# A change to a kernel

A Trainium2 kernel in raw Bass. Each change is traced through the code before it is run; then its result is given, and at the end why.

## The inputs

From the reference program:

~~~python
kernel_name = 'mk_flamingo_gated_d1_seqx_r4_f73c15'
~~~

The reference program's inputs, by name, type and shape:

~~~text
x: float32 [64, 128, 256]
ctx_768: float32 [64, 128, 192]
g_xattn: float32 [1]
g_ffn: float32 [1]
L0_xattn_wq: float32 [256, 256]
L0_xattn_bq: float32 [256]
L0_xattn_wk: float32 [192, 256]
L0_xattn_bk: float32 [256]
L0_xattn_wv: float32 [192, 256]
L0_xattn_bv: float32 [256]
L0_xattn_wo: float32 [256, 256]
L0_xattn_bo: float32 [256]
L0_ffn_router_w: float32 [32, 256]
L0_ffn_router_b: float32 [32]
L0_ffn_weights1: float32 [32, 256, 64]
L0_ffn_bias1: float32 [32, 64]
L0_ffn_weights2: float32 [32, 64, 256]
L0_ffn_bias2: float32 [32, 256]
~~~

## The kernel

This version passes the check below. Parts that the changes do not touch are left out, as marked.

~~~python
import concourse.bass as bass
from concourse import mybir
from concourse.alu_op_type import AluOpType as ALU
from contextlib import ExitStack
F32, F16, BF16 = mybir.dt.float32, mybir.dt.float16, mybir.dt.bfloat16
U32, I32 = mybir.dt.uint32, mybir.dt.int32
ACT = mybir.ActivationFunctionType
X = mybir.AxisListType.X
P = 128
BATCHES, D, DC = 64, 256, 192
HEADS, DH = 16, 16
E, H = 32, 64
# ... lines 13 to 15 left out
TOKENS = BATCHES * P
# ... lines 17 to 20 left out
CH = 4
# ... lines 22 to 27 left out
ROW = D + 4
REGION = TOKENS + 2 * P
PADS = (E // 2) * REGION
ROWS = PADS + P
TILES_PAD = P
TILES = TOKENS // P + E
PACK = 4
NG = 8
NT = 16
PAIRS = TILES // 2
NOBODY = 1 << 20
PADS_AT = 8
SLICE = E // GROUPS
class Group:
    def __init__(self, off):
        self.off = off
        self.par, self.tri = off % 2, off % 3
    def plus(self, d):
        return Group(self.off + d)
    def real(self):
        return 0 <= self.off < GROUPS
    def count(self, per, k=0):
        return self.off * per + k
    def halved(self, per, k=0):
        return (self.off // 2) * per + k
    def thirds(self, per, k=0):
        return (self.off // 3) * per + k
def wait(eng, sem, value):
    if isinstance(value, int) and value <= 0:
        return
    eng.wait_ge(sem, value)
def build(nc, x, ctx_t, g2, wq, bq, wk, bk, wv, bv, wo, bo, rw, rb, w1, b1, w2, b2, out):
    es = ExitStack()
    with es:
        def sb(name, shape, dt=F32):
            return es.enter_context(nc.sbuf_tensor(name, shape, dt))
        def pb(name):
            return es.enter_context(nc.psum_tensor(name, [P, 512], F32))
        def sem(name):
            return es.enter_context(nc.semaphore(name))
        q_image = nc.dram_tensor("q_image", [2, KT, 2, DH, HP, GT], F16, kind="Internal").ap()
        k_image = nc.dram_tensor("k_image", [2, KT, 2, DH, HP, GT], F16, kind="Internal").ap()
        rows = nc.dram_tensor("expert_rows", [ROWS, ROW], F32, kind="Internal").ap()
        ident = sb("ident", [P, P])
        tri = sb("tri", [P, P], BF16)
        ones = sb("ones", [P, P], BF16)
# ... lines 74 to 77 left out
        sign_e = sb("sign_e", [P, E])
        base_e = sb("base_e", [P, E])
        run = sb("run", [P, E])
# ... lines 81 to 98 left out
        pad = sb("pad", [P, ROW])
# ... lines 100 to 136 left out
        lg = sb("lg", [P, GB, E])
# ... lines 138 to 140 left out
        hot = sb("hot", [P, GB, E])
        hots = sb("hots", [P, GB, E], BF16)
        posn = sb("posn", [P, GB, E])
        pos = sb("pos", [P, GB])
        posi = sb("posi", [P, GB], U32)
        ids = sb("ids", [P, GB], I32)
        cnt = sb("cnt", [P, E])
        til = sb("til", [P, E])
        end = sb("end", [P, E])
        zero_e = sb("zero_e", [P, E])
        zero_ids = sb("zero_ids", [P, GB], I32)
        eps_c = sb("eps_c", [P, GB])
        minus = sb("minus", [P, GB])
        group_c = sb("group_c", [P, GB], I32)
        carry_p = sb("carry_p", [P, 8])
        carry_v = sb("carry_v", [P, 4])
        jcol = sb("jcol", [P, 1])
        iota_e = sb("iota_e", [P, E])
# ... lines 159 to 169 stand in the diff
        yr = xn2[:].rearrange("p (a u) n -> p a u n", a=2)
        ido = posn[:].rearrange("p b e -> p (b e)")[:, 0:NG].bitcast(U32)
        yo = [buf[:, 2 * u:2 * u + 2, :] for buf in (xin, xn) for u in range(2)]
        gn = (yin_flat.rearrange("p (a u n) -> p a u n", a=2, u=2),
              xres[:].rearrange("p (a u) n -> p a u n", a=2))
        gx = qs[:].rearrange("p a k t -> p (a k t)").rearrange("p (g a u k t) -> p g a u k t", g=2, a=2, u=2, k=KT)
        hs = ks[:].rearrange("p a k t -> p (a k t)")[:, 0:4 * P].rearrange("p (g u t) -> p g u t", g=2, u=2)
        S = [pb("S0"), pb("S1")]
        ST = [pb("ST0"), pb("ST1")]
        AV = [pb("AV0"), pb("AV1")]
        M = [pb("M0"), pb("M1")]
        names = """consts w_in w_in2 w_in3 bqk_in w_raw8 w_hi w_lo g_in tanh_done bias_in bv_wide bvwo_ready
        gb_a gb_done row_in pool_set av_set b2_w b2_hi b2_lo
        ln1_st ln1_mv ln1_sm xn_done y_hi y_t xt_ready xt_hi xt_lo q_ready q_hi q_lo k_ready k_hi k_lo
        v_ready v_done
        s_ready s_max mt_ready m_done st_ready exp_done av_ready av_out o_ready nrm_r nrm_done at_ready
# ... lines 186 to 192 stand in the diff
        y_in = [sem("y_in0"), sem("y_in1")]
        xr_in = [sem("xr_in0"), sem("xr_in1")]
        ew_in = sem("ew_in")
        q_out = sem("q_out")
        k_out = sem("k_out")
        stk = [sem("stk0"), sem("stk1"), sem("stk2")]
# ... lines 199 to 205 stand in the diff
        Q_AT = {4: 0, 5: 1}
        K_AT = {7: 0, 8: 1}
        ROUTE_AT = 3
        RANKS_AT = 11
        X2_AT = {12: 1, 14: 0}
        block = es.enter_context(nc.Block())
# ... lines 212 to 223 stand in the diff
        def tiles_schedule(fstep, lead):
            def pairs(p):
                def get(d):
                    j = p + d
                    return (j, j % 2, j % (NG // 2), j // (NG // 2)) if 0 <= j < PAIRS else None
                return get
            for p in range(-lead, PAIRS + 3):
                fstep(pairs(p))
        @block.sync
        def _(sp):
            def load_x(a):
                if not a.real():
                    return
                wait(sp, s_["xn_done"], a.count(1))
                sp.dma_start(xin[:, :, :],
                             x[a.count(GB):a.count(GB, GB), :, :].rearrange("b p n -> p b n")).then_inc(x_in[a.par], 16)
                wait(sp, s_["y_hi"], a.count(3))
# ... lines 241 to 245 left out
            sp.dma_start(wraw2[:, 0:2, :], wv.rearrange("(t p) n -> p t n", p=P)).then_inc(s_["w_in2"], 16)
            sp.dma_start(bvc[:, :], bv).then_inc(s_["bias_in"], 16)
            sp.dma_start(bo_b[:, :], bo.partition_broadcast(P)).then_inc(s_["bias_in"], 16)
            sp.dma_start(b2raw[:, 1, :], b1).then_inc(s_["bias_in"], 16)
            sp.dma_start(b2raw[:, 0, :], b2).then_inc(s_["bias_in"], 16)
            sp.dma_start(rw_raw[:, :, :], rw.rearrange("(t p) n -> p t n", p=P)).then_inc(s_["bias_in"], 16)
            sp.dma_start(rb_b[:, :], rb.partition_broadcast(P)).then_inc(s_["bias_in"], 16)
            sp.dma_start(wraw2[:, 2:4, :], wo.rearrange("(t p) n -> p t n", p=P)).then_inc(s_["w_in3"], 16)
            sp.wait_ge(s_["pool_set"], 1)
            sp.dma_start(rows[PADS:PADS + P, :], pad[:, :]).then_inc(pad_out, 16)
            for buf in range(3):
                for t in range(KT):
                    sp.dma_start(kstk[64 * t + STACK:64 * t + STACK + 1, buf, :, :],
                                 ms_row[:].unsqueeze(1).to_broadcast([1, HP, GT])).then_inc(s_["row_in"], 16)
            sp.wait_ge(s_["row_in"], 16 * 6)
            def send_max(n1):
                if n1.real():
                    wait(sp, s_["m_done"], n1.count(1, 1))
# ... lines 264 to 269 stand in the diff
                    load_x(s.plus(4))
                if a.real():
                    for t in range(KT):
                        wait(sp, s_["q_hi"], a.count(2, t + 1))
                        sp.dma_start(q_image[a.par, t, 1].rearrange("d j n -> j d n"), qs[:, 0, t, :]
                                     ).then_inc(q_out, 16)
                    for t in range(KT):
                        wait(sp, s_["q_lo"], a.count(2, t + 1))
                        sp.dma_start(q_image[a.par, t, 0].rearrange("d j n -> j d n"), qs[:, 1, t, :]
                                     ).then_inc(q_out, 16)
                    for t in range(KT):
                        wait(sp, s_["k_hi"], a.count(2, t + 1))
                        sp.dma_start(k_image[a.par, t, 0].rearrange("d j n -> j d n"), ks[:, 0, t, :]
                                     ).then_inc(k_out, 16)
                    for t in range(KT):
                        wait(sp, s_["k_lo"], a.count(2, t + 1))
                        sp.dma_start(k_image[a.par, t, 1].rearrange("d j n -> j d n"), ks[:, 1, t, :]
                                     ).then_inc(k_out, 16)
                if p.real():
                    wait(sp, s_["ew_r8"], p.count(2))
                    wait(sp, s_["ew_lo"], p.count(2))
                    sp.dma_start(w1r[:, :], w1[:, p.count(SLICE * KT * H):p.count(SLICE * KT * H, SLICE * KT * H)]).then_inc(ew_in, 16)
                    sp.dma_start(w2r[:, :], w2[:, p.count(SLICE * D):p.count(SLICE * D, SLICE * D)]).then_inc(ew_in, 16)
                send_max(n1)
                if a.real():
                    def stack(dst, src, first):
                        for t in range(KT):
                            rows_of = 64 * t
                            sp.dma_start(dst[rows_of:rows_of + DH], src[t, first]).then_inc(stk[a.tri], 16)
                            sp.dma_start(dst[rows_of + DH:rows_of + 3 * DH], src[t].rearrange("a d j n -> (a d) j n")
                                         ).then_inc(stk[a.tri], 16)
                    if g.real():
                        wait(sp, s_["st_ready"], g.count(CHUNKS, CHUNKS))
                    wait(sp, q_out, a.count(64, 64))
                    stack(qstk[:, a.tri, :, :], q_image[a.par], 1)
                    wait(sp, k_out, a.count(64, 64))
                    stack(kstk[:, a.tri, :, :], k_image[a.par], 0)
                if n1.real():
# ... lines 308 to 323 stand in the diff
                    for t in range(m, m + NG // 2):
# ... lines 325 to 335 stand in the diff
        @block.gpsimd
        def _(pool):
            g_ = nc.gpsimd
            def carry(site):
                return g_.tensor_tensor(carry_p[:, site:site + 1], zero_e[:, 0:1], zero_e[:, 0:1], ALU.add)
            g_.memset(ident[:], 0.0)
            g_.memset(tri[:], 1.0)
            g_.memset(ones[:], 1.0)
            g_.memset(ones16[:], 1.0)
            g_.memset(half[:], -0.5)
            g_.memset(zero_e[:], 0.0)
            g_.memset(eps_c[:], EPS)
            g_.memset(minus[:], -1.0)
            g_.memset(group_c[:], GT)
            g_.memset(zero_ids[:], 0)
            g_.memset(hots[:], 0.0)
            g_.iota(rank_e[:], pattern=[[-1, E]], base=E, channel_multiplier=0, allow_small_or_imprecise_dtypes=True)
            g_.iota(iota_e[:], pattern=[[1, E]], base=0, channel_multiplier=0, allow_small_or_imprecise_dtypes=True)
            g_.iota(jcol[:], pattern=[[0, 1]], base=0, channel_multiplier=1, allow_small_or_imprecise_dtypes=True)
            g_.iota(ids[:], pattern=[[P, GB]], base=-GT, channel_multiplier=1)
            g_.iota(base_e[:].rearrange("p (i o) -> p i o", o=2), pattern=[[REGION, E // 2], [REGION - 1, 2]],
                    base=0, channel_multiplier=0, allow_small_or_imprecise_dtypes=True)
            g_.iota(sign_e[:].rearrange("p (i o) -> p i o", o=2), pattern=[[0, E // 2], [-2, 2]],
                    base=1, channel_multiplier=0, allow_small_or_imprecise_dtypes=True)
            g_.memset(ms_row[:], MS)
            for n in range(PACK):
                g_.memset(places[:, :, n:n + 1], float(E ** n))
            g_.memset(v[:], 1.0)
            g_.memset(x2[:, :, :, D + 3:D + 4], 0.0)
            g_.memset(pad[:], 0.0).then_inc(s_["consts"], 1)
            pool.wait_ge(s_["consts"], 1)
            g_.memset(pad[:, D + 2:D + 3].bitcast(U32), NOBODY)
            g_.tensor_copy(run[:], base_e[:])
            g_.affine_select(out=tri[:], in_=tri[:], compare_op=ALU.is_gt, fill=0.0, base=0,
                             pattern=[[1, P]], channel_multiplier=-1)
            g_.affine_select(out=ident[:], in_=ident[:], compare_op=ALU.not_equal, fill=1.0, base=0,
                             pattern=[[1, P]], channel_multiplier=-1).then_inc(s_["pool_set"], 1)
            pool.wait_ge(s_["pool_set"], 1)
            def norm_scale(mv, st, ve, rs, nm, shift, k0):
                link = s_[st]
                g_.tensor_tensor(ve, mv[:, :, 1], eps_c[:], ALU.add).then_inc(link, 1)
# ... lines 377 to 379 left out
                g_.tensor_tensor(nm, mv[:, :, 0], rs, ALU.mult).then_inc(link, 1)
                wait(pool, link, k0(3))
                g_.tensor_tensor(shift, nm, minus[:], ALU.mult).then_inc(link, 1)
                wait(pool, link, k0(4))
            def step(s):
                nxt, a, n1, g, f, r = s.plus(4), s.plus(3), s.plus(1), s, s.plus(-1), s.plus(-2)
                if a.real():
# ... lines 387 to 390 left out
                    g_.tensor_tensor(ys[:, 0, :], yin[:, 0, :], zeros, ALU.add).then_inc(s_["y_t"], 1)
                    g_.tensor_tensor(ys[:, 2, :], yin[:, 1, :], zeros, ALU.add).then_inc(s_["y_t"], 1)
                    wait(pool, s_["y_t"], a.count(2, 2))
                    g_.tensor_tensor(ys[:, 1, :], yin[:, 0, :], ys[:, 0, :], ALU.subtract).then_inc(s_["y_hi"], 1)
# ... lines 395 to 398 left out
                    g_.tensor_tensor(ys[H:P, 2, :], yin[H:P, 1, :], ys[H:P, 2, :], ALU.subtract).then_inc(s_["y_hi"], 2)
                    wait(pool, s_["y_hi"], a.count(3, 3))
                if n1.real():
                    wait(pool, s_["ew_hi"], n1.count(2, 2))
                    o1, c1 = n1.count(SLICE * KT * P), SLICE * KT * P
                    g_.tensor_tensor(w1s[:, 1, o1:o1 + c1].rearrange("p (c u n) -> p c u n", u=2, n=H),
                                     w1r[:].rearrange("p (c n) -> p c n", n=H).unsqueeze(2).to_broadcast([P, SLICE * KT, 2, H]),
                                     w1s[:, 0, o1:o1 + c1].rearrange("p (c u n) -> p c u n", u=2, n=H),
                                     ALU.subtract).then_inc(s_["ew_lo"], 1)
                    o2, c2 = n1.count(SLICE * D), SLICE * D
                    g_.tensor_tensor(w2s[:, 1, o2:o2 + c2], w2r[:], w2s[:, 0, o2:o2 + c2],
                                     ALU.subtract).then_inc(s_["ew_lo"], 1)
                if f.real():
                    wait(pool, s_["ln2_mv"], f.count(GB, GB))
                    wait(pool, s_["ids_done"], f.count(2))
                    g_.tensor_tensor(ids[:], ids[:], group_c[:], ALU.add).then_inc(s_["ids_done"], 1)
                    norm_scale(mv2, "ln2_sm", ve2[:], x2[:, f.par, :, D], nm2[:], x2[:, f.par, :, D + 1], lambda k: f.count(4, k))
                    wait(pool, s_["ids_done"], f.count(2, 1))
                    g_.tensor_tensor(x2[:, f.par, :, D + 2].bitcast(I32), ids[:], zero_ids[:], ALU.add).then_inc(s_["ids_done"], 1)
                    wait(pool, s_["x2t_ready"], f.count(2))
                    carry(4 + s.par)
                    for b in range(GB):
                        last = g_.tensor_scalar(xn2[:, b, :], x2[:, f.par, b, 0:D], x2[:, f.par, b, D:D + 1],
                                                x2[:, f.par, b, D + 1:D + 2], ALU.mult, ALU.add)
                    last.then_inc(s_["xn2_done"], 1)
                if g.real():
                    wait(pool, xr_in[g.par], g.halved(16, 16))
                    if g.off == 0:
                        pool.wait_ge(s_["gb_done"], 1)
                    g_.tensor_tensor(xres[:, :, :], xres[:, :, :],
# ... lines 429 to 434 stand in the diff
                                              in_=x2[:, r.par, b, :], in_offset=None).then_inc(scat[r.par], 16)
                if nxt.real():
                    wait(pool, s_["ln1_mv"], nxt.count(GB, GB))
                    norm_scale(mv1, "ln1_sm", ve1[:], rs1[:], nm1[:], ve1[:], lambda k: nxt.count(4, k))
                    wait(pool, s_["xt_ready"], nxt.count(2))
                    carry(s.par)
                    for b in range(GB):
                        last = g_.tensor_scalar(xn[:, b, :], xin[:, b, :], rs1[:, b:b + 1], ve1[:, b:b + 1],
                                                ALU.mult, ALU.add)
                    last.then_inc(s_["xn_done"], 1)
            schedule(step)
            def two_tiles(n, lap):
                wait(pool, s_["f_carry"], lap * (NG // 2) + (n // 2 + 1))
                wait(pool, s_["f_out"], lap * (NG // 2) + (n // 2 + 1))
                carry(6).then_inc(s_["f_carry"], 1)
                for m in (n, n + 1):
                    g_.indirect_dma_start(out=out, out_offset=bass.IndirectOffsetOnAxis(ap=ido[:, m:m + 1], axis=0),
                                          in_=yo[m // 2][:, m % 2, :], in_offset=None, bounds_check=TOKENS - 1, oob_is_err=False
                                          ).then_inc(t_out[m], 16)
            carry(7).then_inc(s_["f_carry"], 1)
            for lap in range(TILES // NG):
                for n in range(0, NG, 2):
                    two_tiles(n, lap)
        @block.scalar
        def _(act):
# ... lines 460 to 507 left out
            def max_row(n1):
# ... lines 509 to 512 left out
                a_.activation(mrow[:, :], M[1][0:HEADS, :], ACT.Copy, scale=-1.0 / MS).then_inc(s_["m_done"], 1)
# ... lines 514 to 523 left out
            def xt_hi(a, t):
                act.wait_ge(s_["xt_ready"], a.count(2, t + 1))
                wait(act, s_["y_ready"], a.count(2, -6))
                a_.copy(xt[:, 0, t, :], M[t][:]).then_inc(s_["xt_hi"], 1)
            def q_hi(a, t):
                act.wait_ge(s_["q_ready"], a.count(2, t + 1))
                wait(act, q_out, a.count(64))
                a_.activation(qs[:, 0, t, :], M[t][:], ACT.Identity, bias=bqk8[:, 0, t:t + 1]).then_inc(s_["q_hi"], 1)
            def k_hi(a, t):
                act.wait_ge(s_["k_ready"], a.count(2, t + 1))
                wait(act, k_out, a.count(64))
                a_.activation(ks[:, 0, t, :], M[t][:], ACT.Identity, bias=bqk8[:, 1, t:t + 1]).then_inc(s_["k_hi"], 1)
            def x2_whole(a, f, n, t):
# ... lines 537 to 540 left out
                a_.copy(x2t[:, 0, t, :], M[t][:]).then_inc(s_["x2t_hi"], 1)
            def step(s):
# ... lines 543 to 561 left out
                    if a.real():
                        act.wait_ge(s_["q_ready"], a.count(2, 2))
                    if f.real():
                        act.wait_ge(s_["lg_ready"], f.count(1, 1))
                    for t in range(KT):
                        act.wait_ge(s_["at_ready"], g.count(2, t + 1))
                        a_.copy(at[:, 0, t, :], S[t][:]).then_inc(s_["at_hi"], 1)
                if a.real():
                    for t in range(2):
                        act.wait_ge(s_["v_ready"], a.count(2, t + 1))
                        wait(act, s_["av_ready"], a.count(CHUNKS, -2 * CHUNKS))
                        heads = 2 * HEADS * VW
                        vv = v[:, a.tri, t * heads:t * heads + heads].rearrange("p (h d) -> p h d", d=VW)[:, :, 0:DH]
                        a_.activation(vv, ST[t][:].rearrange("p (h d) -> p h d", d=DH), ACT.Copy,
                                      scale=1.0 / WS).then_inc(s_["v_done"], 1)
                if s.off == -3:
                    late_weights()
                if p.real():
# ... lines 580 to 589 stand in the diff
                wait(act, s_["f_t"], j + (-3))
                a_.activation(gn[j // 2 % 2][:, i, 1, :], gt[lap % 2][:, 2 * m + 1, 0:D], ACT.Identity,
                              bias=gt[lap % 2][:, 2 * m + 1, D + 1:D + 2], scale=gt[lap % 2][:, 2 * m + 1, D:D + 1]
                              ).then_inc(s_["f_norm1"], 1)
            def moved_hi(p):
                j, i, m, lap = p
                act.wait_ge(s_["f_t"], j + 1)
                wait(act, s_["f_h"], j + (-1))
                a_.copy(gx[:, i, 0, :, :, :], S[i][:].rearrange("p (u k t) -> p u k t", u=2, k=KT)).then_inc(s_["f_hi"], 1)
            def hidden_hi(p):
                j, i, m, lap = p
                act.wait_ge(s_["f_h"], j + 1)
                wait(act, s_["f_y"], j + (-1))
                a_.activation(hs[:, i, :, :], ST[i][:, 0:2 * P].rearrange("p (u t) -> p u t", u=2), ACT.Relu
                              ).then_inc(s_["f_hs"], 1)
            def relu_out(p):
                j, i, m, lap = p
                act.wait_ge(s_["f_y"], j + 1)
                wait(act, s_["f_out"], j + (-1))
# ... lines 609 to 617 left out
        def _(dve):
# ... lines 619 to 623 left out
            def early_weights():
                dve.wait_ge(s_["w_hi"], 2)
                v_.tensor_tensor(wq_s[:, 1, :, :], wraw[:, 0:2, :], wq_s[:, 0, :, :], ALU.subtract).then_inc(s_["w_lo"], 1)
                v_.tensor_tensor(wk_s[:, 1, :, :], wraw[:, 2:4, :], wk_s[:, 0, :, :], ALU.subtract).then_inc(s_["w_lo"], 1)
                dve.wait_ge(s_["w_hi"], 4)
                v_.tensor_tensor(wv_s[:, 1, :, :], wraw2[:, 0:2, :], wv_s[:, 0, :, :], ALU.subtract).then_inc(s_["w_lo"], 1)
                dve.wait_ge(s_["pool_set"], 1)
            def late_weights():
                dve.wait_ge(s_["b2_hi"], 2)
                for n in (E, 3 * E):
                    v_.tensor_tensor(b2hl[n:n + E, :, :], b2raw[n:n + E, :, :], b2hl[n:n + E, :, :], ALU.subtract).then_inc(s_["b2_lo"], 1)
                v_.tensor_tensor(etmp[:, 0:2, :], ident[:, 0:2 * E].rearrange("p (a e) -> p a e", e=E),
                                 ident[:, 2 * E:4 * E].rearrange("p (a e) -> p a e", e=E), ALU.add).then_inc(s_["b2_lo"], 1)
                dve.wait_ge(s_["b2_lo"], 3)
                v_.tensor_tensor(pick16[:], etmp[:, 0, :], etmp[:, 1, :], ALU.add).then_inc(s_["b2_lo"], 1)
                v_.tensor_tensor(rw_s[:, 1, :, :], rw_raw[:], rw_s[:, 0, :, :], ALU.subtract).then_inc(s_["w_lo"], 1)
                dve.wait_ge(s_["bvwo_ready"], 1)
                v_.tensor_tensor(gbias[:], AV[0][:, 0:D], bo_b[:], ALU.add).then_inc(s_["gb_a"], 1)
                dve.wait_ge(s_["gb_a"], 1)
                dve.wait_ge(s_["tanh_done"], 1)
                v_.tensor_scalar(gbias[:], gbias[:], tg[:, 0:1], None, ALU.mult).then_inc(s_["gb_done"], 1)
                dve.wait_ge(s_["w_hi"], 7)
                v_.tensor_tensor(wo_s[:, 1, :, :], wraw2[:, 2:4, :], wo_s[:, 0, :, :], ALU.subtract).then_inc(s_["w_lo"], 1)
# ... lines 647 to 666 left out
            def rank_post(r, n):
                link = s_["rk_link"]
                if n == 0:
                    dve.wait_ge(s_["rk_ready"], r.count(1, 1))
                    v_.tensor_tensor(posn[:], M[0][:, 0:GB * E].rearrange("p (b e) -> p b e", b=GB),
                                     run[:].unsqueeze(1).to_broadcast([P, GB, E]), ALU.add).then_inc(link, 1)
                    dve.wait_ge(link, r.count(3, 1))
                    v_.tensor_tensor(run[:], M[0][:, GB * E:GB * E + E], run[:], ALU.add).then_inc(s_["rk_read"], 1)
                    v_.tensor_tensor(posn[:], posn[:], hot[:], ALU.mult).then_inc(link, 1)
# ... lines 676 to 685 left out
            def lo_part(dst, src, hi, ready, n, done, bias=None):
                dve.wait_ge(s_[ready], n)
                if bias is None:
                    v_.tensor_tensor(dst, src, hi, ALU.subtract).then_inc(s_[done], 1)
                else:
                    v_.scalar_tensor_tensor(out=dst, in0=src, scalar=bias, in1=hi, op0=ALU.add,
                                            op1=ALU.subtract).then_inc(s_[done], 1)
            def logits(f):
                dve.wait_ge(s_["lg_ready"], f.count(1, 1))
                v_.scalar_tensor_tensor(out=lg[:], in0=M[0][:, 0:GB * E].rearrange("p (b e) -> p b e", b=GB), scalar=1.0 / WS,
                                        in1=rb_b[:].unsqueeze(1).to_broadcast([P, GB, E]), op0=ALU.mult, op1=ALU.add
                                        ).then_inc(s_["lg_done"], 1)
            def route(r, n):
                link = s_["route"]
                ranks_e = rank_e[:].unsqueeze(1).to_broadcast([P, GB, E])
                if n == 0:
                    dve.wait_ge(s_["lg_done"], r.count(1, 1))
                    v_.reduce_max(lmax[:], lg[:], X).then_inc(link, 1)
                if n == 1:
                    dve.wait_ge(link, r.count(5, 1))
                    v_.tensor_tensor(pick[:], lg[:], lmax[:].unsqueeze(2).to_broadcast([P, GB, E]), ALU.is_ge).then_inc(link, 1)
                if n == 2:
                    dve.wait_ge(link, r.count(5, 2))
                    v_.tensor_tensor(pick[:], pick[:], ranks_e, ALU.mult).then_inc(link, 1)
# ... lines 710 to 712 left out
                if n == 4:
                    dve.wait_ge(link, r.count(5, 4))
                    v_.tensor_tensor(hot[:], ranks_e, first[:].unsqueeze(2).to_broadcast([P, GB, E]),
                                     ALU.is_equal).then_inc(link, 1)
                if n == 5:
                    dve.wait_ge(link, r.count(5, 5))
                    v_.tensor_tensor(hots[:], hot[:], sign_e[:].unsqueeze(1).to_broadcast([P, GB, E]), ALU.mult
                                     ).then_inc(s_["hot_done"], 1)
            def step(s):
                nxt, a, n1, g, f, r = s.plus(4), s.plus(3), s.plus(1), s, s.plus(-1), s.plus(-2)
                for c in range(CHUNKS):
# ... lines 724 to 732 left out
                    if a.real() and c - 1 in XN_AT:
                        t = XN_AT[c - 1]
                        lo_part(xt[:, 1, t, :], M[t][:], xt[:, 0, t, :], "xt_hi", a.count(2, t + 1), "xt_lo")
                    if a.real() and c - 1 in Q_AT:
                        t = Q_AT[c - 1]
                        lo_part(qs[:, 1, t, :], M[t][:], qs[:, 0, t, :], "q_hi", a.count(2, t + 1), "q_lo", bqk8[:, 0, t:t + 1])
                    if a.real() and c - 1 in K_AT:
                        t = K_AT[c - 1]
                        lo_part(ks[:, 1, t, :], M[t][:], ks[:, 0, t, :], "k_hi", a.count(2, t + 1), "k_lo", bqk8[:, 1, t:t + 1])
# ... lines 742 to 745 left out
                    if f.real() and c - 1 in X2_AT:
                        t = X2_AT[c - 1]
                        lo_part(x2t[:, 1, t, :], M[t][:], x2t[:, 0, t, :], "x2t_hi", f.count(2, 2 - t), "x2t_lo")
                if nxt.real() and n1.real():
                    next_stats(nxt)
                if s.off == -4:
                    next_stats(nxt)
                    early_weights()
                if s.off == -3:
                    late_weights()
                if g.real():
                    banks = [bank[:].rearrange("p (h d) -> p h d", d=32) for bank in (S[0], S[1], AV[0], AV[1])]
                    for part in ((0, 1, 2), (3,)):
# ... lines 759 to 761 left out
                        for b in part:
                            dve.wait_ge(s_["nrm_r"], g.count(4, b + 1))
                            v_.tensor_tensor(an[:, b, :].rearrange("p (h d) -> p h d", d=DH), banks[b][:, :, 0:DH],
                                             rec[:, b, :].unsqueeze(2).to_broadcast([P, HEADS, DH]), ALU.mult
# ... lines 766 to 771 left out
                if g.real():
                    dve.wait_ge(s_["xb_done"], g.count(1, 1))
                    pg = g.plus(-2)
                    if pg.real():
                        wait(dve, scat[pg.par], pg.halved(16 * GB, 16 * GB))
                    for t in range(2):
                        dve.wait_ge(s_["y_ready"], g.count(2, t + 1))
                        v_.scalar_tensor_tensor(out=x2[:, g.par, 2 * t:2 * t + 2, 0:D],
                                                in0=M[t][:].rearrange("p (b n) -> p b n", b=2), scalar=1.0 / WS,
                                                in1=xres[:, 2 * t:2 * t + 2, :], op0=ALU.mult, op1=ALU.add
                                                ).then_inc(s_["x2_done"], 1)
                if g.real():
                    dve.wait_ge(s_["x2_done"], g.count(2, 2))
            schedule(step)
            link, n = s_["t_link"], [0]
            def then(ins):
                n[0] += 1
                ins.then_inc(link, 1)
                dve.wait_ge(link, n[0])
            def floored(dst, src, add):
                then(v_.tensor_scalar(dst, src, float(add), 1.0 / P, ALU.add, ALU.mult))
# ... lines 793 to 804 stand in the diff
            then(v_.reduce_sum(eidx[:, 0:1], ecmp[:], X))
            then(v_.tensor_scalar(ehot[:], iota_e[:], eidx[:, 0:1], None, ALU.is_equal))
            then(v_.tensor_tensor(etmp[:, 3, :], end[:], til[:], ALU.subtract))
            then(v_.tensor_tensor(etmp[:, 0, :], etmp[:, 3, :], ehot[:], ALU.mult))
            then(v_.tensor_scalar(etmp[:, 3, :], sign_e[:], -1.0, (P - 1) / 2.0, ALU.add, ALU.mult))
# ... lines 810 to 818 stand in the diff
            v_.tensor_scalar(eidx[:, 0:1], eidx[:, 0:1], float(E - 1), None, ALU.min).then_inc(s_["t_cols"], 1)
            dve.wait_ge(s_["t_tr"], 1)
            then(v_.tensor_copy(trow[:, 1, :], M[0][0:1, P:2 * P]))
            packed = pick[0:1].rearrange("p b e -> p (b e)").rearrange("p (w n) -> p w n", n=PACK)
# ... lines 823 to 828 stand in the diff
                wait(dve, s_["f_t"], j + (-3))
                v_.tensor_scalar(gn[j // 2 % 2][:, i, 0, :], gt[lap % 2][:, 2 * m, 0:D], gt[lap % 2][:, 2 * m, D:D + 1],
                                 gt[lap % 2][:, 2 * m, D + 1:D + 2], ALU.mult, ALU.add).then_inc(s_["f_norm"], 1)
            def moved_lo(p):
                j, i, m, lap = p
                dve.wait_ge(s_["f_hi"], j + 1)
                v_.tensor_tensor(gx[:, i, 1, :, :, :], S[i][:].rearrange("p (u k t) -> p u k t", u=2, k=KT),
                                 gx[:, i, 0, :, :, :], ALU.subtract).then_inc(s_["f_lo"], 1)
            def hidden_lo(p):
                j, i, m, lap = p
                dve.wait_ge(s_["f_hs"], j + 1)
                v_.scalar_tensor_tensor(out=hs[H:P, i, :, :], in0=ST[i][H:P, 0:2 * P].rearrange("p (u t) -> p u t", u=2),
                                        scalar=0.0, in1=hs[H:P, i, :, :], op0=ALU.max, op1=ALU.subtract
                                        ).then_inc(s_["f_hlo"], 1)
            def finish(p):
                j, i, m, lap = p
                dve.wait_ge(s_["f_yr"], j + 1)
                for u in range(2):
# ... lines 847 to 853 stand in the diff
                    if p is not None:
                        stage(p)
            tiles_schedule(fstep, lead=2)
        @block.tensor
        def _(pe):
            t_ = nc.tensor
            pe.wait_ge(s_["pool_set"], 1)
            pe.wait_ge(s_["w_lo"], 3)
            def late_weights():
                pe.wait_ge(s_["av_set"], 1)
                pe.wait_ge(s_["bv_wide"], 1)
                pe.wait_ge(s_["w_in3"], 16)
                for t in range(KT):
                    last = t_.matmul(AV[0][:, 0:D], bvb[:, t, :], wraw2[:, 2 + t, :], start=(t == 0), stop=(t == KT - 1))
                last.then_inc(s_["bvwo_ready"], 1)
            def scores_wait(n1, c):
                if c == 0:
                    pe.wait_ge(stk[n1.tri], n1.thirds(128, 128))
# ... lines 872 to 881 left out
            def score_pairs(n1, g, c):
# ... lines 883 to 889 left out
                for i in range(CH):
                    cols = slice(i * P, (i + 1) * P)
                    if n1.real():
                        row, hp = 64 * (cs // 2), CH * (cs % 2) + i
                        last = t_.matmul(S[(c + 1) % 2][:, cols], qstk[row:row + STACK, n1.tri, hp, tok],
                                         kstk[row:row + STACK, n1.tri, hp, tok], start=True, stop=True)
                        if i == CH - 1:
                            last.then_inc(s_["s_ready"], 1)
                    if g.real():
                        row, hp = 64 * (ct // 2), CH * (ct % 2) + i
                        last = t_.matmul(ST[c % 2][:, cols], kstk[row:row + STACK + 1, g.tri, hp, tok],
                                         qstk[row:row + STACK + 1, g.tri, hp, tok], start=True, stop=True)
                        if i == CH - 1:
                            last.then_inc(s_["st_ready"], 1)
            def times_v(g, c):
# ... lines 905 to 911 left out
                for i in range(CH):
                    h = (b * HEADS + CH * cc + i) * VW
                    last = t_.matmul(AV[b % 2][32 * i:32 * i + VW, cc * P:(cc + 1) * P], v[:, g.tri, h:h + VW],
                                     pt[:, c % NPT, i * P:(i + 1) * P], start=True, stop=True)
                last.then_inc(s_["av_ready"], 1)
            def max_t(n1, a, f):
# ... lines 918 to 922 left out
                for b in range(GB):
                    last = t_.transpose(M[1][0:HEADS, b * P:(b + 1) * P], mx[:, b, :], ident[:])
                last.then_inc(s_["mt_ready"], 1)
            def normed_t(a, n1, f, t):
                if t == 0:
                    pe.wait_ge(s_["xn_done"], a.count(1, 1))
                wait(pe, s_["k_lo"], a.count(2, t - 1) if a.off > 0 else 0)
# ... lines 930 to 933 left out
                for b in range(GB):
                    last = t_.transpose(M[t][:, b * P:(b + 1) * P], xn[:, b, t * P:(t + 1) * P], ident[:])
                last.then_inc(s_["xt_ready"], 1)
            def queries(a, m):
                pe.wait_ge(s_["xt_lo"], a.count(2, 2))
                split_matmul(M[m][:], [(wq_s[:, i, t, m * P:(m + 1) * P], xt[:, j, t, :])
                                       for t in range(KT) for i, j in THREE]).then_inc(s_["q_ready"], 1)
            def keys(a, m):
# ... lines 942 to 945 left out
                split_matmul(M[m][:], [(wk_s[:, i, t, col], ys[:, j, :]) for i, t, j in
                                       ((0, 0, 0), (1, 0, 0), (0, 0, 1), (0, 1, 2), (1, 1, 2))]
                             ).then_inc(s_["k_ready"], 1)
            def x2_t(a, f, r, t):
# ... lines 950 to 957 left out
                for b in range(GB):
                    last = t_.transpose(M[t][:, b * P:(b + 1) * P], xn2[:, b, t * P:(t + 1) * P], ident[:])
                last.then_inc(s_["x2t_ready"], 1)
            def ranks(r, a):
# ... lines 962 to 966 left out
                t_.matmul(M[0][:, 0:GB * E], tri[:], oh, start=True, stop=False)
                for b in range(1, GB):
                    last_b = b == GB - 1
                    t_.matmul(M[0][:, b * E:GB * E], ones[:], oh[:, 0:(GB - b) * E], start=False, stop=last_b)
                for b in range(GB):
                    last = t_.matmul(M[0][:, GB * E:GB * E + E], ones[:], oh[:, b * E:(b + 1) * E],
# ... lines 973 to 976 left out
            def split_matmul(bank, pairs):
                for n, (w, m) in enumerate(pairs):
                    last = t_.matmul(bank, w, m, start=(n == 0), stop=(n == len(pairs) - 1))
                return last
            THREE = ((0, 0), (1, 0), (0, 1))
            def step(s):
# ... lines 983 to 998 left out
                def heads_back(b):
                    pe.wait_ge(s_["av_out"], g.count(4, b + 1))
                    bank = (S[0], S[1], AV[0], AV[1])[b]
                    for cc in range(4):
                        last = t_.transpose(bank[:, cc * P:(cc + 1) * P], ot[:, b, cc * P:(cc + 1) * P], ident[:])
# ... lines 1004 to 1018 left out
                if s.off == -2:
# ... lines 1020 to 1032 left out
                if f.real():
                    pe.wait_ge(s_["x2t_lo"], f.count(2, 2))
                    for b in range(GB):
                        tok = slice(b * P, (b + 1) * P)
                        last = split_matmul(M[0][:, b * E:(b + 1) * E],
                                            [(x2t[:, i, t, tok], rw_s[:, j, t, :]) for t in range(KT) for i, j in THREE])
                    last.then_inc(s_["lg_ready"], 1)
                if g.real():
                    pe.wait_ge(s_["nrm_done"], g.count(4, 4))
                    for t in range(KT):
                        for b in range(GB):
                            last = t_.transpose(S[t][:, b * P:(b + 1) * P], an[:, b, t * P:(t + 1) * P], ident[:])
# ... lines 1045 to 1047 left out
                if s.off == -3:
                    late_weights()
                if g.real():
                    if f.real():
                        pe.wait_ge(s_["lg_done"], f.count(1, 1))
                    elif a.real():
                        pe.wait_ge(s_["k_lo"], a.count(2, 2))
                    if n1.real():
                        pe.wait_ge(s_["m_done"], n1.count(1, 1))
                    for t in range(KT):
                        pe.wait_ge(s_["at_lo"], g.count(2, t + 1))
                        for b in range(GB):
                            tok = slice(b * P, (b + 1) * P)
                            for n, (i, j) in enumerate(THREE):
                                last = t_.matmul(M[b // 2][:, (b % 2) * D:(b % 2) * D + D], at[:, i, t, tok], wo_s[:, j, t, :],
                                                 start=(t == 0 and n == 0 and b % 2 == 0),
                                                 stop=(t == KT - 1 and n == 2 and b % 2 == 1))
                            if t == KT - 1 and b % 2:
                                last.then_inc(s_["y_ready"], 1)
            schedule(step)
            pe.wait_ge(s_["t_cols"], 1)
# ... lines 1069 to 1074 stand in the diff
            pe.wait_ge(s_["b2_lo"], 4)
            words, held, one = {}, {}, {}
            def experts(j):
                for u in range(2):
                    t = 2 * j + u
                    one[t] = pe.snap((words[t // PACK] >> (5 * (t % PACK))) & (E - 1))
                    held[t] = pe.snap(one[t] * D)
            def moved(p):
                j, i, m, lap = p
                pe.wait_ge(s_["f_norm"], j + 1)
                wait(pe, s_["f_lo"], j + (-1))
                for u in range(2):
                    if u:
                        pe.wait_ge(s_["f_norm1"], j + 1)
                    for k in range(KT):
                        col = u * D + k * P
                        last = t_.transpose(S[i][:, col:col + P], gn[j // 2 % 2][:, i, u, k * P:(k + 1) * P], ident[:])
                last.then_inc(s_["f_t"], 1)
            def hidden(p):
                j, i, m, lap = p
                pe.wait_ge(s_["f_lo"], j + 1)
                wait(pe, s_["f_hlo"], j + (-1))
                for u in range(2):
                    e = held[2 * j + u]
                    bank = ST[i][:, u * P:(u + 1) * P]
                    t_.matmul(bank, b2hl[:, 1, 0:P], pick16[:, bass.ds(one[2 * j + u], 1)].to_broadcast([P, P]), start=True, stop=False)
                    for n in range(KT * 3):
                        k, (w, x_) = n // 3, THREE[n % 3]
                        last = t_.matmul(bank, w1s[:, w, bass.ds(e + k * P, P)], gx[:, i, x_, u, k, :],
                                         start=False, stop=(n == KT * 3 - 1))
                last.then_inc(s_["f_h"], 1)
            def output(p):
                j, i, m, lap = p
                pe.wait_ge(s_["f_hlo"], j + 1)
                wait(pe, s_["f_yr"], j + (-1))
                for u in range(2):
                    cols = bass.ds(held[2 * j + u], D)
                    bank = AV[i][:, u * D:(u + 1) * D]
                    t_.matmul(bank, pick16[:, bass.ds(one[2 * j + u], 1)].to_broadcast([P, P]), b2hl[:, 0, :], start=True, stop=False)
                    t_.matmul(bank, hs[:, i, u, :], w2s[:, 0, cols], start=False, stop=False)
                    last = t_.matmul(bank, hs[:, i, u, :], w2s[:, 1, cols], start=False, stop=True)
# ... lines 1116 to 1169 left out
~~~

## The check

Each version is built for the chip and then run in the instruction-level simulator with its race detector on. The run must end, and the outputs must be finite and agree with the reference within bounds. A version can fail by a data race, a semaphore race, a deadlock, NaN or inf, wrong values, a read of memory that it has not written, or a refusal by the build. The simulator fills memory that was never written with NaN and refuses most reads of bytes that still belong to an earlier tile.

## Change 1, to the kernel above

~~~diff
--- before.py
+++ after.py
@@ -159,11 +159,13 @@
         ecmp = sb("ecmp", [P, E])
         eidx = sb("eidx", [P, 2])
         ehot = sb("ehot", [P, E])
-        etmp = sb("etmp", [P, 4, E])
-        ered = sb("ered", [P, 4])
+        etmp = sb("etmp", [P, 5, E])
+        ered = sb("ered", [P, 5])
+        place = sb("place", [P, 3])
+        diag = sb("diag", [P, 2, P], BF16)
+        again = sb("again", [P, P], U32)
         places = sb("places", [1, TILES_PAD // PACK, PACK])
         trow = w1r[0:1, 0:2 * P].bitcast(U32).rearrange("p (a b) -> p a b", a=2)
-        prow = sb("prow", [1, E], U32)
         yin_flat = yin[:].rearrange("p a n -> p (a n)")
         gt = (x2[:].rearrange("p a b n -> p (a b) n"),
               v[:].rearrange("p a n -> p (a n)")[:, 0:NG * ROW].rearrange("p (b n) -> p b n", b=NG))
@@ -186,7 +188,7 @@
         at_hi at_lo xb_done y_ready x2_done ln2_st ln2_mv ln2_sm xn2_done x2t_ready x2t_hi x2t_lo
         lg_ready lg_done route hot_done rk_ready rk_read rk_link pos_done ids_done
         ew_r8 ew_hi ew_lo
-        t_link p_rows t_cols t_tr t_rows
+        t_link t_diag t_wide t_cols t_tr t_rows
         f_norm f_norm1 f_t f_hi f_lo f_h f_hs f_hlo f_y f_yr f_out f_carry""".split()
         s_ = {n: sem(n) for n in names}
         x_in = [sem("x_in0"), sem("x_in1")]
@@ -199,7 +201,7 @@
         m_in = [sem("m_in0"), sem("m_in1")]
         scat = [sem("scat0"), sem("scat1")]
         pad_out = sem("pad_out")
-        pads_done = [sem(f"pads_done{n}") for n in range(E // PADS_AT)]
+        pads_done = sem("pads_done")
         t_in = [sem(f"t_in{n}") for n in range(NT)]
         t_out = [sem(f"t_out{n}") for n in range(NG)]
         XN_AT = {0: 0, 1: 1}
@@ -212,12 +214,6 @@
         def schedule(step):
             for n in range(-4, GROUPS + 2):
                 step(Group(n))
-        def pad_rows(eng, k):
-            for e in range(PADS_AT * k, PADS_AT * k + PADS_AT, PADS_AT // 2):
-                ends = nc.values_load_multi_w_load_instructions(prow[0:1, e:e + PADS_AT // 2], engines=[eng.engine],
-                                                                min_val=0, max_val=PADS)[1]
-                for r in ends:
-                    eng.dma_start(rows[bass.ds(r, P), :], pad[:, :]).then_inc(pads_done[k], 16)
         def load_row(eng, row, first, n, top):
             return nc.values_load_multi_w_load_instructions(trow[0:1, row, bass.ds(first, n)], engines=[eng.engine],
                                                             min_val=0, max_val=top)[1]
@@ -264,6 +260,10 @@
                     for half in range(2):
                         sp.dma_start(qstk[64 * half + STACK:64 * half + STACK + 1, n1.tri, :, :],
                                      mrow[HP * half:HP * half + HP, :]).then_inc(m_in[n1.par], 16)
+            def first_rows(k):
+                for e in range(PADS_AT * k, PADS_AT * k + PADS_AT):
+                    row = (e // 2) * REGION + (REGION - P) * (e % 2)
+                    sp.dma_start(rows[row:row + P, :], pad[:, :]).then_inc(pads_done, 16)
             def step(s):
                 a, p, n1, g = s.plus(3), s.plus(2), s.plus(1), s
                 if s.off > -4:
@@ -308,16 +308,13 @@
                     wait(sp, s_["x2_done"], n1.count(2))
                     sp.dma_start(xres[:, :, :],
                                  x[n1.count(GB):n1.count(GB, GB), :, :].rearrange("b p n -> p b n")).then_inc(xr_in[n1.par], 16)
+                if -2 <= s.off < E // PADS_AT - 2:
+                    first_rows(s.off + 2)
             schedule(step)
-            def pads_landed(k):
-                sp.wait_ge(pads_done[k], 16 * PADS_AT)
-            sp.wait_ge(s_["p_rows"], 1)
+            sp.wait_ge(s_["t_rows"], 1)
             sp.wait_ge(pad_out, 16)
-            pad_rows(sp, 0)
-            sp.wait_ge(s_["t_rows"], 1)
             wait(sp, scat[0], 16 * GB * GROUPS // 2)
             wait(sp, scat[1], 16 * GB * GROUPS // 2)
-            pads_landed(0)
             def tiles_of(k):
                 for m in range(k * NG, k * NG + NG, NG // 2):
                     first = load_row(sp, 1, m, NG // 2, PADS)
@@ -325,11 +322,7 @@
                         wait(sp, s_["f_out"], t // 2 + 1 - NT // 2)
                         sp.dma_start(gt[t % NT // NG][:, t % NG, :], rows[bass.ds(first[t - m], P), :]
                                      ).then_inc(t_in[t % NT], 16)
-            tiles_of(0)
-            pad_rows(sp, 3)
-            for k in range(1, TILES // NG):
-                if k < E // PADS_AT:
-                    pads_landed(k)
+            for k in range(TILES // NG):
                 tiles_of(k)
             for n in range(NG):
                 wait(sp, t_out[n], 16 * TILES // NG)
@@ -429,6 +422,8 @@
                                      gbias[:].unsqueeze(1).to_broadcast([P, GB, D]), ALU.add).then_inc(s_["xb_done"], 1)
                 if r.real():
                     wait(pool, s_["pos_done"], r.count(1, 1))
+                    if r.off == 0:
+                        pool.wait_ge(pads_done, 16 * E)
                     carry(2 + s.par)
                     for b in range(GB):
                         g_.indirect_dma_start(out=rows[:, :], out_offset=bass.IndirectOffsetOnAxis(ap=posi[:, b:b + 1], axis=0),
@@ -580,10 +575,6 @@
                     expert_raw(p)
                     expert_hi(p)
             schedule(step)
-            act.wait_ge(s_["p_rows"], 1)
-            act.wait_ge(pad_out, 16)
-            pad_rows(act, 1)
-            pad_rows(act, 2)
             def normed(p):
                 j, i, m, lap = p
                 act.wait_ge(t_in[(2 * j + 1) % NT], (2 * j + 1) // NT * 16 + 16)
@@ -793,12 +784,9 @@
                 then(v_.tensor_scalar(dst, dst, -0.498, 8388608.0, ALU.add, ALU.add))
                 then(v_.tensor_scalar(dst, dst, 8388608.0, 1.0, ALU.subtract, ALU.max))
             dve.wait_ge(s_["rk_read"], GROUPS)
-            then(v_.tensor_scalar(etmp[:, 0, :], sign_e[:], -1.0, (P - 1) / 2.0, ALU.add, ALU.mult))
-            then(v_.tensor_tensor(etmp[:, 1, :], etmp[:, 0, :], run[:], ALU.add))
-            v_.tensor_copy(prow[:], etmp[0:1, 1, :]).then_inc(s_["p_rows"], 1)
-            dve.wait_ge(s_["p_rows"], 1)
             then(v_.tensor_tensor(cnt[:], run[:], base_e[:], ALU.subtract))
             then(v_.tensor_tensor(cnt[:], cnt[:], sign_e[:], ALU.mult))
+            v_.tensor_scalar(etmp[:, 4, :], cnt[:], float(P), 0.0, ALU.subtract, ALU.max)
             floored(til[:], cnt[:], P - 1)
             then(v_.tensor_tensor_scan(end[:], til[:], zero_e[:], 0.0, ALU.add, ALU.add))
             then(v_.tensor_scalar(ecmp[:], end[:], jcol[:, 0:1], None, ALU.is_le))
@@ -810,9 +798,13 @@
             then(v_.tensor_tensor(etmp[:, 3, :], etmp[:, 3, :], base_e[:], ALU.add))
             then(v_.tensor_tensor(etmp[:, 1, :], etmp[:, 3, :], ehot[:], ALU.mult))
             then(v_.tensor_tensor(etmp[:, 2, :], sign_e[:], ehot[:], ALU.mult))
+            then(v_.tensor_tensor(etmp[:, 4, :], etmp[:, 4, :], ehot[:], ALU.mult))
             then(v_.tensor_copy(etmp[:, 3, :], ehot[:]))
             then(v_.reduce_sum(ered[:], etmp[:], X))
             then(v_.tensor_scalar(eidx[:, 1:2], jcol[:], ered[:, 0:1], float(P), ALU.subtract, ALU.mult))
+            then(v_.tensor_copy(place[:, 0:1], eidx[:, 1:2]))
+            then(v_.tensor_scalar(eidx[:, 1:2], eidx[:, 1:2], ered[:, 4:5], None, ALU.min))
+            v_.tensor_tensor(place[:, 1:2], place[:, 0:1], eidx[:, 1:2], ALU.subtract)
             then(v_.tensor_scalar(eidx[:, 1:2], eidx[:, 1:2], ered[:, 2:3], ered[:, 1:2], ALU.mult, ALU.add))
             then(v_.tensor_scalar(ered[:, 3:4], ered[:, 3:4], -float(PADS), float(PADS), ALU.mult, ALU.add))
             then(v_.tensor_tensor(eidx[:, 1:2], eidx[:, 1:2], ered[:, 3:4], ALU.add))
@@ -823,6 +815,15 @@
             then(v_.tensor_tensor(packed, M[0][0:1, 0:P].rearrange("p (w n) -> p w n", n=PACK), places[:], ALU.mult))
             then(v_.reduce_sum(ecmp[0:1, 0:TILES_PAD // PACK], packed, X))
             v_.tensor_copy(trow[:, 0, 0:TILES_PAD // PACK], ecmp[0:1, 0:TILES_PAD // PACK]).then_inc(s_["t_rows"], 1)
+            then(v_.tensor_scalar(place[:, 1:2], place[:, 1:2], -(P - 1) / 2.0, None, ALU.add))
+            then(v_.tensor_scalar(place[:, 2:3], jcol[:], -(P - 1) / 2.0, None, ALU.add))
+            then(v_.tensor_scalar(diag[:, 0, :], ident[:], ered[:, 2:3], None, ALU.mult))
+            v_.tensor_scalar(diag[:, 1, :], ident[:], place[:, 1:2], None, ALU.mult).then_inc(s_["t_diag"], 1)
+            dve.wait_ge(s_["t_wide"], 1)
+            early, late = lg[:].rearrange("p b e -> p (b e)"), hot[:].rearrange("p b e -> p (b e)")
+            then(v_.tensor_scalar(early, M[1][:, 0:P], place[:, 2:3], None, ALU.mult))
+            then(v_.tensor_tensor(late, early, M[1][:, P:2 * P], ALU.is_lt))
+            then(v_.tensor_scalar(again[:], late, float(NOBODY), None, ALU.mult))
             def normed(p):
                 j, i, m, lap = p
                 dve.wait_ge(t_in[2 * j % NT], 2 * j // NT * 16 + 16)
@@ -847,7 +848,8 @@
                     wait(dve, t_out[2 * m + u], lap * 16)
                 v_.scalar_tensor_tensor(out=yo[m], in0=yr[:, i, :, :], scalar=tg[:, 1:2], in1=gt[lap % 2][:, 2 * m:2 * m + 2, 0:D],
                                         op0=ALU.mult, op1=ALU.add)
-                v_.tensor_copy(ido[:, 2 * m:2 * m + 2], gt[lap % 2][:, 2 * m:2 * m + 2, D + 2].bitcast(U32)).then_inc(s_["f_out"], 1)
+                v_.tensor_tensor(ido[:, 2 * m:2 * m + 2], gt[lap % 2][:, 2 * m:2 * m + 2, D + 2].bitcast(U32),
+                                 again[:, 2 * j:2 * j + 2], ALU.bitwise_or).then_inc(s_["f_out"], 1)
             def fstep(at_):
                 for d, stage in ((0, moved_lo), (-1, hidden_lo), (2, normed), (-3, finish)):
                     p = at_(d)
@@ -1069,6 +1071,9 @@
             for n in range(2):
                 last = t_.transpose(M[0][0:1, n * P:(n + 1) * P], eidx[:, n:n + 1], ident[:])
             last.then_inc(s_["t_tr"], 1)
+            pe.wait_ge(s_["t_diag"], 1)
+            t_.matmul(M[1][:, 0:2 * P], ones[:], diag[:].rearrange("p a n -> p (a n)"), start=True, stop=True
+                      ).then_inc(s_["t_wide"], 1)
             pe.wait_ge(s_["t_rows"], 1)
             pe.wait_ge(s_["ew_lo"], 2 * GROUPS)
             pe.wait_ge(s_["ew_hi"], 2 * GROUPS)
~~~

### Trace

**Step 1, hunks in order.**
1. `etmp` grows to 5 rows and `ered` to 5 columns. `place`, `diag` (BF16) and `again` (U32) are new, and `prow` goes.
2. Semaphore `p_rows` goes; `t_diag` and `t_wide` come.
3. `pads_done` becomes one semaphore.
4. `pad_rows` goes.
5. `first_rows(k)` on SP writes fixed rows of `rows`.
6. SP calls it at s = -2..1. The SP tail drops the `pads_done` waits and the `p_rows` wait.
7. Pool waits `pads_done >= 16 * E` before the first scatter.
8. The ACT tail loses its pad DMAs and its waits.
9. The DVE tail drops `prow`, adds `etmp[:, 4]`, `place` and the min, then builds `diag` and `again` using `lg`, `hot` and `M[1]`.
10. `finish` ORs ids with `again`.
11. PE adds one matmul into `M[1][:, 0:256]`.

**Step 2, rows padded in advance.** `first_rows` uses `(e // 2) * REGION + (REGION - P) * (e % 2)`, with REGION = 8192 + 256 = 8448. For e=0 it covers rows 0..127. For e=1 it covers 8320..8447; `base_e` for e=1 is REGION-1 = 8447 and counts downward, so its first 128 places are exactly these. For e=31 the start is 15*8448+8320 = 135040, ending at 135167, just below PADS = 135168. Calls k=0..3 give 32 DMAs, and 32*16 = 512 = `16 * E`. Each k occurs once, because `-2 <= s.off < 2`.

**Step 3, is pad ready and are the writes ordered?** SP has passed `sp.wait_ge(s_["pool_set"], 1)`, and it already sends `pad` to the PADS rows after that. The scatters for r=0 come at s=2, behind `pool.wait_ge(pads_done, 16 * E)`. Several DMAs share the semaphore, but only the full total is awaited, so partial completions cannot satisfy the wait. The tile loads on SP wait for both `scat` totals. Every scatter follows Pool's wait, so the pad writes precede the loads through Pool. The PADS rows are covered by `pad_out`.

**Step 4, can Pool at s=2 block SP at s=1?** SP in step 1 needs `y_hi` 15 for `load_x` of group 5, which is a=4, done in Pool step 1. It needs `xn_done` 5 (nxt=4, Pool step 0) and `ew_lo` 6 (n1=2, Pool step 1). The last wait is `x2_done` 4, DVE's group 1, which needs `xb_done` 2 from Pool step 1. Pool's wait is in step 2, so nothing returns to it. No cycle shows in the printed lines.

**Step 5, the clipped tile start.** `etmp[:, 4]` = max(cnt-128, 0), and `ered[:, 4:5]` selects the tile's expert. All five `etmp` rows are written before the reduce.
- cnt=300, start tile s0: local starts are 0, 128, 256, min 172, giving 0, 128, 172. The shift `place[:, 1:2]` is 0, 0, 84. The third tile covers local 172..299, all scattered.
- cnt=50: start 0, with rows 50..127 padded by `first_rows`.
- cnt=0: `til` is at least 1, and the tile is all pads.

So no row is read unwritten. An even expert starts at base+local; an odd one at base-127-local through the sign in `ered[:, 2:3]`. An unused tile has a zero `ehot`: min(j*128, 0) = 0, and the start becomes PADS.

**Step 6, does `again` mark exactly the duplicates?** A duplicate is a row whose position is below the shift. Even: p-63.5 < shift-63.5. Odd: 63.5-p < shift-63.5, so 127-p < shift, and partition p holds local clipped+127-p. Both agree. For cnt=300, partitions 0..83 of an even third tile are marked. For a full tile, -63.5 < -63.5 is false at p=0, so nothing is marked. In an unused tile, 0 < j*128-63.5 marks everything, harmless since those ids are NOBODY.

**Step 7, precision and the broadcast.** `diag` is BF16. Values for live tiles lie in -63.5..63.5, half-integers needing at most 7 significand bits, so they are exact. Signs are ±1. Unused tiles round but stay large and positive. `ones` times diagonal gives out[m, n] = value of tile n on every partition. The output is 256 fp32 columns, in one bank. Both operands are BF16, and `start=True` resets the accumulation.

**Step 8, is M[1] free?** Its last printed use in the schedule is the x2 transposes for f=15. They are read by ACT (`x2t_hi`), then by DVE's `lo_part`, which waits for it. PE waits `x2t_lo` before the logits, hence before this matmul. The printed tail stages use S, ST and AV. PE lines after 1116 are left out. DVE reads `M[1]` only after `t_wide`; its nearby `M[0]` reads are in another bank.

**Step 9, handshake.** DVE order is `t_cols`, wait `t_tr`, `t_rows`, `t_diag`, wait `t_wide`. PE order is `t_tr`, wait `t_diag`, matmul, wait `t_rows`. DVE raises `t_rows` and `t_diag` without needing `t_wide`, so both advance. Removed `p_rows` leaves no waiter; ACT's `normed` waits on `t_in`, which SP raises after `t_rows`.

**Step 10, DVE instructions without `then`.** `etmp[:, 4, :]` is written after `cnt` is awaited and read after many awaited later instructions on the same queue. The Trainium skill's VectorE page says one intervening DVE operation removes the stale read.

`v_.tensor_tensor(place[:, 1:2], place[:, 0:1], eidx[:, 1:2], ALU.subtract)` reads `eidx[:, 1:2]` and the very next instruction writes it. Is that write-after-read unsafe? ScalarE and VectorE queues are strict FIFO in the Trainium skill's PSUM page, but whether that makes the unawaited overwrite safe is left open here. `place[:, 1:2]` itself is read much later, after awaited instructions. `diag[:, 0]` is awaited before `diag[:, 1]` raises `t_diag`.

**Step 11, reused buffers and operands.** `lg` and `hot` are [P, 4, 32], 128 columns flattened. Their printed uses are all on DVE; PE reads `hots`. The flattened outputs match [P, 128]. `late` takes one PSUM and one SBUF input, which is legal. `again` = 0 or 2^20, exact in U32. In `finish`, `bitwise_or` has three U32 [P, 2] operands; bitwise operations are exact on raw bits. Index 2j+2 reaches 96 at j=47, below 128. Token | 2^20 exceeds TOKENS-1, so the output scatter skips it.

**Step 12, space.** Growth is 128+4+12+512+512 bytes per partition, less 128 for `prow`: about 1 KiB. The total cannot be formed because declarations are left out. Semaphores fall by two.

**Step 13, weighing.** No fault was found. The riskiest new access is the tile load of rows 0..127 of a short expert together with scatters over those rows; `pool.wait_ge(pads_done, 16 * E)` closes it, with the `scat` waits on SP. Residual risk lies in the unawaited `eidx` overwrite, the hidden PE tail and the unseen space total. The forecast is a pass.

Verdict before the run: it passes the check (chance of passing: 84 in 100).

### Result

The version passed the check.

## Why change 1 passed

A near version failed with a data race:

~~~text
RaceCondition: Single-core race (core 0)
WRITE(out) without proper synchronization with prior op WRITE(out) that updates t_out1 to 16, but this WRITE only waited on t_out1 >= 0. Both are SDMA packets (numbered per (queue, engine) ring, over the whole run, in the order their producers registered them): prior is packet #65 on SWDGE queue 0 (qPoolDynamic) engine 7; current is packet #66 on SWDGE queue 0 (qPoolDynamic) engine 0: different SDMA engines of one queue, and nothing but a waited semaphore orders packets across engines. Remedy: wait the earlier DMA's semaphore before issuing the later one, or keep every packet of one destinatio [cut]
[cut]
~~~

From that version to this one (the hunks that bear on the fault; 2 others are left out):

~~~diff
--- before.py
+++ after.py
@@ -800,5 +803,7 @@
             then(v_.reduce_sum(ered[:], etmp[:], X))
             then(v_.tensor_scalar(eidx[:, 1:2], jcol[:], ered[:, 0:1], float(P), ALU.subtract, ALU.mult))
+            then(v_.tensor_copy(place[:, 0:1], eidx[:, 1:2]))
             then(v_.tensor_scalar(eidx[:, 1:2], eidx[:, 1:2], ered[:, 4:5], None, ALU.min))
+            v_.tensor_tensor(place[:, 1:2], place[:, 0:1], eidx[:, 1:2], ALU.subtract)
             then(v_.tensor_scalar(eidx[:, 1:2], eidx[:, 1:2], ered[:, 2:3], ered[:, 1:2], ALU.mult, ALU.add))
             then(v_.tensor_scalar(ered[:, 3:4], ered[:, 3:4], -float(PADS), float(PADS), ALU.mult, ALU.add))
@@ -811,4 +816,13 @@
             then(v_.reduce_sum(ecmp[0:1, 0:TILES_PAD // PACK], packed, X))
             v_.tensor_copy(trow[:, 0, 0:TILES_PAD // PACK], ecmp[0:1, 0:TILES_PAD // PACK]).then_inc(s_["t_rows"], 1)
+            then(v_.tensor_scalar(place[:, 1:2], place[:, 1:2], -(P - 1) / 2.0, None, ALU.add))
+            then(v_.tensor_scalar(place[:, 2:3], jcol[:], -(P - 1) / 2.0, None, ALU.add))
+            then(v_.tensor_scalar(diag[:, 0, :], ident[:], ered[:, 2:3], None, ALU.mult))
+            v_.tensor_scalar(diag[:, 1, :], ident[:], place[:, 1:2], None, ALU.mult).then_inc(s_["t_diag"], 1)
+            dve.wait_ge(s_["t_wide"], 1)
+            early, late = lg[:].rearrange("p b e -> p (b e)"), hot[:].rearrange("p b e -> p (b e)")
+            then(v_.tensor_scalar(early, M[1][:, 0:P], place[:, 2:3], None, ALU.mult))
+            then(v_.tensor_tensor(late, early, M[1][:, P:2 * P], ALU.is_lt))
+            then(v_.tensor_scalar(again[:], late, float(NOBODY), None, ALU.mult))
             def normed(p):
                 j, i, m, lap = p
@@ -835,5 +849,6 @@
                 v_.scalar_tensor_tensor(out=yo[m], in0=yr[:, i, :, :], scalar=tg[:, 1:2], in1=gt[lap % 2][:, 2 * m:2 * m + 2, 0:D],
                                         op0=ALU.mult, op1=ALU.add)
-                v_.tensor_copy(ido[:, 2 * m:2 * m + 2], gt[lap % 2][:, 2 * m:2 * m + 2, D + 2].bitcast(U32)).then_inc(s_["f_out"], 1)
+                v_.tensor_tensor(ido[:, 2 * m:2 * m + 2], gt[lap % 2][:, 2 * m:2 * m + 2, D + 2].bitcast(U32),
+                                 again[:, 2 * j:2 * j + 2], ALU.bitwise_or).then_inc(s_["f_out"], 1)
             def fstep(at_):
                 for d, stage in ((0, moved_lo), (-1, hidden_lo), (2, normed), (-3, finish)):
@@ -1057,4 +1072,7 @@
                 last = t_.transpose(M[0][0:1, n * P:(n + 1) * P], eidx[:, n:n + 1], ident[:])
             last.then_inc(s_["t_tr"], 1)
+            pe.wait_ge(s_["t_diag"], 1)
+            t_.matmul(M[1][:, 0:2 * P], ones[:], diag[:].rearrange("p a n -> p (a n)"), start=True, stop=True
+                      ).then_inc(s_["t_wide"], 1)
             pe.wait_ge(s_["t_rows"], 1)
             pe.wait_ge(s_["ew_lo"], 2 * GROUPS)
~~~

Clipping a tile's start with `ered[:, 4:5]` keeps its load inside rows already written, but it makes the last tile of an expert re-read rows of the tile before. With 300 tokens the starts are 0, 128 and 172, so 84 rows are computed twice, with the same token ids. Both tiles would then scatter to the same rows of `out`. Nothing makes one of these scatters wait for the other: `two_tiles` waits only on `f_carry` and `f_out` before it issues, and each scatter raises its own `t_out[m]`.

The line that keeps this right is the `ALU.bitwise_or` with `again[:, 2 * j:2 * j + 2]` in `finish`. A repeated row's id gains `NOBODY` = 1048576, above TOKENS - 1 = 8191, and `bounds_check=TOKENS - 1, oob_is_err=False` drops it. The mask is true where the centred position is below `place[:, 1:2]`, for both signs, and its live bfloat16 values are exact.

The near version clips too, but copies the ids unmasked. Its message shows two WRITE(out) packets on engines 7 and 0 of qPoolDynamic, the later having waited only `t_out1 >= 0`. The pair is likely the scatter of tile 1 and that of a following tile of the same expert. The deciding rule is in the message and the DMA page: only a waited semaphore orders packets across engines.

The trace in hindsight. The forecast was right. Steps 5 and 6 decided it, with step 11 adding that `Token | 2^20 exceeds TOKENS-1`; they establish that each repeated row is dropped. Step 13 ranked the tile load over padded rows as the riskiest access, while the near version broke at the duplicate scatters to `out`; the trace closed these as a matter of index correctness and did not name the race. Steps 4, 8 and 12 rested partly on left-out lines: the full wait cycle, later PE work and the space total. The pass settles those for the build and simulator, along with the unawaited overwrite of `eidx[:, 1:2]` in step 10; it settles nothing about the chip.

To carry over. When a change clips tile starts so that tiles overlap, check that each repeated row is masked out of the final indirect scatter, or that the overlapping scatters are ordered by a waited semaphore.
